# A change to a kernel

A Trainium2 kernel in raw Bass for eight cores. Each change is traced through the code before it is run; then its result is given, and at the end why.

## The inputs

From the reference program:

~~~python
kernel_name = 'mk_sandwich_d1_jaxref_2048_a8a6bc'
def setup_inputs(seed: int = 0):
    np.random.seed(seed)
    _w = jnp.asarray
    def _L0_attn_setup():
        import jax, jax.numpy as jnp
        import numpy as np
        HEADS = 16
        key = jax.random.key(seed)
        ks = jax.random.split(key, 5)
        B, T, D = (2, 2048, 2048)
        s = 0.02
        return {'x': jax.random.normal(ks[0], (B, T, D), dtype=jnp.float32), 'Wq': jax.random.normal(ks[1], (D, D), dtype=jnp.float32) * s, 'Wk': jax.random.normal(ks[2], (D, D), dtype=jnp.float32) * s, 'Wv': jax.random.normal(ks[3], (D, D), dtype=jnp.float32) * s, 'Wo': jax.random.normal(ks[4], (D, D), dtype=jnp.float32) * s}
    _L0_attn_in = _L0_attn_setup()
    def _L0_ffn_setup():
        import jax, jax.numpy as jnp
        import numpy as np
        HIDDEN = 2048
        INTER = 5632
        B, S = (2, 2048)
        def _ternary(key, shape):
            return jax.random.randint(key, shape, -1, 2).astype(jnp.float32)
        key = jax.random.key(seed)
        ks = jax.random.split(key, 7)
        x = jax.random.normal(ks[0], (B, S, HIDDEN), dtype=jnp.float32)
        gate_w = _ternary(ks[1], (INTER, HIDDEN))
        up_w = _ternary(ks[2], (INTER, HIDDEN))
        down_w = _ternary(ks[3], (HIDDEN, INTER))
        gate_s = jax.random.uniform(ks[4], (INTER,), minval=0.01, maxval=0.1, dtype=jnp.float32)
        up_s = jax.random.uniform(ks[5], (INTER,), minval=0.01, maxval=0.1, dtype=jnp.float32)
        down_s = jax.random.uniform(ks[6], (HIDDEN,), minval=0.01, maxval=0.1, dtype=jnp.float32)
        return {'x': x, 'gate_w': gate_w, 'up_w': up_w, 'down_w': down_w, 'gate_s': gate_s, 'up_s': up_s, 'down_s': down_s}
    _L0_ffn_in = _L0_ffn_setup()
    _d = {
        "L0_attn_x": _L0_attn_in["x"],
        "L0_attn_Wq": _L0_attn_in["Wq"],
        "L0_attn_Wk": _L0_attn_in["Wk"],
        "L0_attn_Wv": _L0_attn_in["Wv"],
        "L0_attn_Wo": _L0_attn_in["Wo"],
        "L0_ffn_gate_w": _L0_ffn_in["gate_w"],
        "L0_ffn_up_w": _L0_ffn_in["up_w"],
        "L0_ffn_down_w": _L0_ffn_in["down_w"],
        "L0_ffn_gate_s": _L0_ffn_in["gate_s"],
        "L0_ffn_up_s": _L0_ffn_in["up_s"],
        "L0_ffn_down_s": _L0_ffn_in["down_s"],
    }
    _x0 = _d["L0_attn_x"]
    _d["L0_attn_x"] = jax.random.normal(jax.random.fold_in(jax.random.key(seed), 1), (4, 4096, 2048), dtype=_x0.dtype)
    del _x0
    return _d
~~~

## The kernel

This version passes the check below. Parts that the changes do not touch are left out, as marked.

~~~python
import numpy as np
import concourse.bass as bass
import concourse.mybir as mybir
from concourse.bass_utils import run_bass_kernel_spmd
from contextlib import ExitStack
F32 = mybir.dt.float32
BF16 = mybir.dt.bfloat16
AF = mybir.ActivationFunctionType
ALU = mybir.AluOpType
D = 2048
T = 4096
H = 16
ND = 16
NI = 44
NIG = 11
INTER = 5632
INV_SQRT_T = 1.0 / 64.0
EPS = 1e-5
NT = 32
NA = 18
class Side:
    def __init__(self, k):
        self.k = k
        if k == 0:
            self.own = list(range(NA))
            self.order = list(range(NT))
            self.blocks = [(4, 4), (8, 4), (12, 4), (16, 2), (0, 4)]
            self.npe = {4: 1, 8: 2, 12: 2, 16: 2, 0: 0}
            self.cols = False
            self.lag = {4: 2, 8: 2, 12: 1, 16: 0, 0: 2}
            self.ffn = [4, 4, 4, 3, 3]
            self.npt = 6
            self.q_from = 6
            self.q_gap = 1
            self.q_pre = 2
            self.q_cap = 8.0
            self.o_gap = 2
        else:
            self.own = list(range(NA, NT))
            self.order = self.own + list(range(NA))
            self.blocks = [(18, 4), (22, 4), (26, 4), (30, 2)]
            self.npe = {18: 4, 22: 4, 26: 4, 30: 2}
            self.cols = True
            self.lag = {18: 5, 22: 5, 26: 5, 30: 5}
            self.ffn = [4, 4, 3, 3]
            self.npt = 7
            self.q_from = 30
            self.q_gap = 2
            self.q_pre = 1
            self.q_cap = 4.0
            self.o_gap = 0
        self.keys = list(range(self.own[-1] + 1))
        self.tail = [t for t in self.order if t not in self.keys]
        self.n_own = len(self.own)
        self.t_own = 128 * self.n_own
        self.chunks = []
        for own, tiles in ((True, self.own), (False, [t for t in self.keys if t not in self.own])):
            for n in range(0, len(tiles), 4):
                self.chunks.append((own, n, tiles[n], len(tiles[n:n + 4])))
        self.col = {t0: (t0 - self.own[0]) for t0, n in self.blocks}
SIDES = (Side(0), Side(1))
NOUT = 128 * max(sd.n_own for sd in SIDES)
ENGS = ("sync", "tensor", "vector", "scalar", "gpsimd")
DMAQ = ("qc",) + tuple(f"qx{i}" for i in range(3)) + ("qw0", "qw1") \
    + ("qcd", "qs0", "qs1", "qs2", "qs3", "qk0", "qk1", "qv0", "qv1", "qwq0", "qwq1", "qcast") \
    + tuple(f"qwo{i}" for i in range(4)) + tuple(f"qr{i}" for i in range(3)) \
# ... lines 67 to 69 left out
SEMS = ("pe", "dve", "act", "pool") + DMAQ
class Rec:
    def __init__(self):
        self.items = {e: [] for e in ENGS}
        self.cnt = {s: 0 for s in SEMS}
        self.common = {e: 0 for e in ENGS}
        self.seen = {e: {} for e in ENGS}
    def wait(self, eng, ev):
        if ev is None:
            return
        sem, val = ev
        if val <= 0 or self.seen[eng].get(sem, 0) >= val:
            return
        self.seen[eng][sem] = val
        self.items[eng].append(("w", sem, val))
    def op(self, eng, fn, waits=(), inc=None):
        for ev in waits:
            self.wait(eng, ev)
        amt = 0
        if inc is not None:
            amt = 16 if inc in DMAQ else 1
            self.cnt[inc] += amt
        self.items[eng].append(("o", fn, inc, amt))
        return (inc, self.cnt[inc]) if inc else None
    def mark(self, sem):
        return (sem, self.cnt[sem])
    def split(self):
        self.common = {e: len(self.items[e]) for e in ENGS}
class Ctx:
    pass
def build_nc():
    nc = bass.Bass("TRN2", target_bir_lowering=False)
    dts = {}
    for name, shape, dt, kind in [
        ("x", [T, D], F32, "ExternalInput"),
        ("wq", [H, 128, 16 * 128], F32, "ExternalInput"),
        ("wk", [4, 128, 16 * 512], F32, "ExternalInput"),
        ("wv", [4, 128, 16 * 512], F32, "ExternalInput"),
        ("wo", [D, D], F32, "ExternalInput"),
# ... lines 109 to 127 left out
    ]:
        dts[name] = nc.dram_tensor(name, shape, dt, kind=kind)
# ... lines 130 to 132 left out
    def small(name, shape, dt):
        nonlocal off
        n = shape[1] * (4 if dt == F32 else 2)
        t = nc.alloc_sbuf_tensor_at(name, shape, dt, offset=off)
        off += (n + 31) // 32 * 32
        return t
    sh.one = []
# ... lines 140 to 165 left out
    A = nc.alloc_sbuf_tensor_at
# ... lines 167 to 171 left out
    sh.ps = [nc.alloc_psum_tensor(f"ps{i}", [128, 1024], F32) for i in range(4)]
    progs = []
    for sd in SIDES:
        c = Ctx()
        c.nc, c.d, c.sd, c.r = nc, dts, sd, Rec()
# ... lines 177 to 183 left out
    with ExitStack() as stack:
        for name in SEMS:
            sems[name] = stack.enter_context(nc.semaphore(name))
        with nc.Block() as blk:
            def mk(ename):
                def emit(E, items):
                    for it in items:
                        if it[0] == "w":
                            E.wait_ge(sems[it[1]], it[2])
                        else:
                            inst = it[1](E)
                            if it[2] is not None:
                                inst.then_inc(sems[it[2]], it[3])
                def f(E):
                    n = progs[0].r.common[ename]
                    assert n == progs[1].r.common[ename]
                    emit(E, progs[0].r.items[ename][:n])
                    side = E.value_load(dts["side"].ap())
                    with E.If(side < 1):
                        emit(E, progs[0].r.items[ename][n:])
                    with E.Else():
                        emit(E, progs[1].r.items[ename][n:])
# ... lines 206 to 212 left out
def layout(c, base):
    nc, sd = c.nc, c.sd
    kk = sd.k
    def A(name, shape, dt, offset):
        return nc.alloc_sbuf_tensor_at(f"{name}_{kk}", shape, dt, offset=base + offset)
    K = 1024
    TK = 128 * len(sd.keys)
# ... lines 220 to 239 left out
    c.xown = A("xown", [128, ND * sd.t_own], BF16, offset=0)
# ... lines 241 to 259 left out
    c.wqh = [A(f"wqh{i}", [128, 16 * 128], BF16, offset=o_wq + i * 4096) for i in range(2)]
    c.qh = [A(f"qh{i}", [128, sd.t_own], BF16, offset=o_q + i * 2 * sd.t_own) for i in range(2)]
# ... lines 262 to 284 left out
def bank(c, i):
    return c.ps[i // 2][:, (i % 2) * 512:(i % 2) * 512 + 512]
def dma(c, eng, sem, out_ap, in_ap, waits=()):
    return c.r.op(eng, lambda E: E.dma_start(out_ap, in_ap), waits=waits, inc=sem)
def mm(c, out, lhsT, rhs, start, stop, waits=(), inc=False):
    return c.r.op("tensor", lambda E: E.matmul(out, lhsT, rhs, start=start, stop=stop),
                  waits=waits, inc="pe" if inc else None)
def tp(c, out, in_, waits=(), inc=False):
    return c.r.op("tensor", lambda E: E.transpose(out, in_, c.idn[:]),
                  waits=waits, inc="pe" if inc else None)
def vop(c, name, *args, waits=(), **kw):
    return c.r.op("vector", lambda E: VEC[name](E, *args, **kw), waits=waits, inc="dve")
def sop(c, name, *args, waits=(), **kw):
    return c.r.op("scalar", lambda E: ACT[name](E, *args, **kw), waits=waits, inc="act")
def pop(c, name, *args, waits=(), **kw):
    return c.r.op("gpsimd", lambda E: VEC[name](E, *args, **kw), waits=waits, inc="pool")
VEC = {
    "copy": lambda E, o, i: E.tensor_copy(o, i),
# ... lines 303 to 311 left out
ACT = {
# ... lines 313 to 315 left out
def evac(c, which, out, in_, waits):
    if which == "act":
        return sop(c, "copy", out, in_, waits=waits)
    return vop(c, "copy", out, in_, waits=waits)
def cast_list(c):
    d = c.d
# ... lines 322 to 331 left out
        for hf in range(2):
# ... lines 333 to 337 left out
def next_cast(c, waits):
    if c.casts:
        o, i = c.casts.pop(0)
        c.ev_cast = dma(c, "gpsimd", "qcast", o, i, waits=waits)
def phase_a(c):
    d, r, sd = c.d, c.r, c.sd
# ... lines 344 to 351 left out
    e0 = r.mark("pool")
    pop(c, "memset", c.ebig[:, 31:32], 1.0, waits=[e0])
    ev_const = pop(c, "memset", c.ebig[:, 63:64], 1.0, waits=[e0])
    ev_w = {}
    ev_x = {}
    def load_x(t):
        w = [ev_apply[t - 3]] if t >= 3 else []
        ev_x[t] = dma(c, "sync", f"qx{t % 3}", c.xst[t % 3][:],
                      d["x"].ap()[t * 128:(t + 1) * 128, :], waits=w)
# ... lines 361 to 372 left out
    r.split()
    sop(c, "act", c.lva[1][:], c.eps[:], AF.Ln, waits=[ev_const])
    def stats(t):
        if t >= NT:
# ... lines 377 to 386 left out
        e = sop(c, "act", c.lva[b][:], c.mva[b][:, 1:2], AF.Ln, bias=c.eps[:, 0:1],
                waits=[e, ev_const])
        ev_rs[t] = sop(c, "act", c.rsa[b][:], c.lva[b][:], AF.Exp, scale=-0.5, waits=[e])
    stats(0)
    ev_idn = vop(c, "copy", c.idn[:], c.idf[:], waits=[ev_cf])
    ev_ind = vop(c, "copy", c.ind[:], c.indf[:], waits=[ev_cf])
    c.ev_ind = ev_ind
    def apply(t):
# ... lines 395 to 408 left out
    if sd.tail:
        pop(c, "memset", c.xsum[:], 0.0)
        pop(c, "memset", c.nms[:], 0.0)
        ev_zero = pop(c, "memset", c.sbig[:], 0.0)
    def turn(t, hf):
        b = t % 2
        ob = bank(c, 4 + hf).bitcast(BF16)
        for jj in range(8):
            j = hf * 8 + jj
            w = []
            if jj == 0:
                w = [ev_apply[t], ev_idn] + ([ev_xl[(t - 1, hf)]] if t >= 1 else [])
            e = tp(c, ob[:, jj * 128:(jj + 1) * 128], c.xn[b][:, j * 128:(j + 1) * 128],
                   waits=w, inc=(jj == 7))
        ev_tp[t] = e
        dst = c.xown if t < sd.n_own else c.xoth
        tt = t if t < sd.n_own else t - sd.n_own
        ov = dst[:].rearrange("p (j t) -> p j t", j=16)[:, hf * 8:hf * 8 + 8, tt * 128:(tt + 1) * 128]
        ev_xl[(t, hf)] = sop(c, "copy", ov, ob.rearrange("p (j t) -> p j t", j=8), waits=[e])
    ev_pb = [None] * 4
    ev_store = [None] * 4
    ev_vsmm = [None] * 4
    ct = {"tile": 0, "unit": 0}
    c.ev_kv = {}
    pend = []
    skips = [gt + i for own, t0, gt, nt in sd.chunks for i in range(nt) if gt + i > sd.own[0]]
    def flush_vsum():
        while pend:
            pend.pop(0)()
    vbank = [7 if sd.tail else 6, 6, 6, 6]
    def proj_tile(kind, g, cc, i, slot, who):
        own, t0, gt, nt = sd.chunks[cc]
        p0 = t0 if own else sd.n_own + t0
        pb = ct["tile"] % 4
        ct["tile"] += 1
        w512 = c.wres[1 if kind == "k" else 0]
        src, st = (c.xown, sd.t_own) if own else (c.xoth, 128 * NA)
        W = nt * 128
        for j in range(ND):
            w = []
            if j == 0:
                w = [ev_w[f"{kind}{g}"], ev_pb[pb], ev_xl[(p0 + (nt - 1 if kind == "k" else i), 1)]]
            xs = src[:, j * st + t0 * 128:j * st + t0 * 128 + W]
            if kind == "k":
                e = mm(c, bank(c, pb)[:, 0:W], w512[:, j * 512 + i * 128:j * 512 + (i + 1) * 128], xs,
                       start=(j == 0), stop=(j == ND - 1), waits=w, inc=(j == ND - 1))
            else:
                e = mm(c, bank(c, pb), xs[:, i * 128:(i + 1) * 128], w512[:, j * 512:(j + 1) * 512],
                       start=(j == 0), stop=(j == ND - 1), waits=w, inc=(j == ND - 1))
        flush_vsum()
        w = [e, ev_store[slot], ev_vsmm[slot], ev_idn, ev_ind]
        if slot >= 2:
            w.append(ev_apply[max(t for t in range(NT) if t % 3 == 2)])
        if kind == "k":
            ev = evac(c, who, c.stg[slot][:, i * W:(i + 1) * W], bank(c, pb)[:, 0:W], w)
        else:
            sv = c.stg[slot][:, 0:4 * W].rearrange("p (h t) -> p h t", h=4)[:, :, i * 128:(i + 1) * 128]
            ev = evac(c, who, sv, bank(c, pb).rearrange("p (h t) -> p h t", h=4), w)
            u = gt + i
            first, fin = u == skips[0], u == skips[-1] and not sd.tail
            m = 64 if sd.tail else 128
            def vsum(u=u, sv=sv, ev=ev, slot=slot, first=first, fin=fin):
                w = [ev, ev_const] + ([c.ev_vs] if first else [])
                ev_vsmm[slot] = mm(c, bank(c, vbank[g])[0:m, :], c.ebig[:, 31 - u:31 - u + m], sv, start=first,
                                   stop=fin, waits=w, inc=True)
            if u in skips:
                pend.append(vsum)
        ev_pb[pb] = ev
        return ev
    hh = {"n": 0, "idx": 0}
    done_ln = []
    n_step = 2 * n_key + len(sd.tail)
    def pace(idx):
        if not sd.tail:
            return idx + 6
        n = int(1.3 * idx) + 6
        return n if n <= 2 * n_key else 2 * n_key + int(0.6 * (idx - (2 * n_key - 6) / 1.3))
    def ln_steps(upto):
        while hh["n"] < min(upto, n_step):
            n = hh["n"]
            hh["n"] += 1
            if n < 2 * n_key:
                turn_next(n)
            else:
                t = n_key + n - 2 * n_key
                stats(t + 2)
                apply(t + 1)
    def proj_unit(kind, g, cc):
        slot = ct["unit"] % (4 if hh["n"] == n_step else 2)
        ct["unit"] += 1
        own, t0, gt, nt = sd.chunks[cc]
        W = nt * 128
        p0 = t0 if own else sd.n_own + t0
        evs = []
        for i in range(nt if kind == "v" else 4):
            need = 2 * (p0 + (i + 1 if kind == "v" else nt)) if g == 0 else 0
            ln_steps(need if hh["idx"] < 4 else max(need, pace(hh["idx"])))
            hh["idx"] += 1
            who = "act" if i % 2 == 0 else "dve"
            evs.append(proj_tile(kind, g, cc, i, slot, who))
        scr = d["kscr" if kind == "k" else "vscr"].ap()
        ev_store[slot] = dma(
            c, "scalar", f"qs{slot}",
            scr[g * 4:(g + 1) * 4, :, gt * 128:gt * 128 + W].rearrange("h p t -> p h t"),
            c.stg[slot][:, 0:4 * W].rearrange("p (h t) -> p h t", h=4), waits=evs)
        c.ev_kv.setdefault((kind, g), {})[slot] = ev_store[slot]
    def tail_parts():
        ln_steps(n_step)
        e = sop(c, "act", c.xsum[:], c.xsum[:], AF.Identity, bias=c.nms[:, 0:1], waits=[r.mark("dve")])
        e1 = vop(c, "copy", c.xhi[:], c.xsum[:], waits=[e])
        c.ev_xparts = vop(c, "tt", c.xlo[:], c.xsum[:], c.xhi[:], ALU.subtract, waits=[e1])
    def tail_sum():
        o = bank(c, 4)
        for j in range(ND):
            f = slice(j * 128, (j + 1) * 128)
            mm(c, o[:, j:j + 1], c.xhi[:, f], c.onesb[:, 0:1], start=True, stop=False,
               waits=[c.ev_xparts, ev_const, ev_xl[(n_key - 1, 0)]] if j == 0 else ())
            e = mm(c, o[:, j:j + 1], c.xlo[:, f], c.onesb[:, 0:1], start=False, stop=True, inc=True)
        B = c.sbig[:].rearrange("p (k q) -> p q k", q=64)
        e = vop(c, "copy", B[:, NA, 0:16], o[:, 0:16], waits=[e, ev_zero])
        e = vop(c, "tt", B[:, NA, 16:32], o[:, 0:16], B[:, NA, 0:16], ALU.subtract, waits=[e])
        c.ev_lump = vop(c, "copy", B[:, NA + 32, :], B[:, NA, :], waits=[e])
    def lump(g):
        for k in range(32):
            j = k % 16
            mm(c, bank(c, vbank[g])[0:64, :], c.sbig[:, k * 64:(k + 1) * 64],
               c.wres[0][:, j * 512:(j + 1) * 512], start=False, stop=(k == 31),
               waits=[c.ev_lump, ev_w[f"v{g}"]] if k == 0 else (), inc=(k == 31))
    def vsum_out(g):
        flush_vsum()
        if sd.tail:
            lump(g)
        e = r.mark("pe")
        cols = slice(g * 512, (g + 1) * 512)
        ob = bank(c, vbank[g])
        e1 = vop(c, "copy", c.vs[:, cols], ob[0:64, :], waits=[e])
        c.ev_vs = vop(c, "tt", c.vs[32:64, cols], ob[32:64, :], c.vs[32:64, cols],
                      ALU.subtract, waits=[e1])
    c.ev_vs = None
    def turn_next(H_):
        t, hf = H_ // 2, H_ % 2
# ... lines 550 to 562 left out
    for cc in range(nch):
# ... lines 564 to 569 left out
    for g in range(1, 4):
        ev_w[f"v{g}"] = dma(c, "gpsimd", "qw0", c.wres[0][:], d["wv"].ap()[g], waits=[r.mark("pe")])
        for cc in range(nch - 2 if g == 1 else 0, nch):
            if g > 1 and cc % 2 == 1:
                next_cast(c, [r.mark("pe")])
            proj_unit("k", g - 1, cc)
        ev_w[f"k{g}"] = dma(c, "gpsimd", "qw1", c.wres[1][:], d["wk"].ap()[g], waits=[r.mark("pe")])
        for cc in range(nch):
            if cc % 2 == 1:
# ... lines 579 to 585 left out
        if g == 1:
            c.ev_ln1 = [ev_apply[NT - 1], ev_xl[(n_key - 1, 1)]]
            c.ev_wq0 = [dma(c, "gpsimd", f"qwq{h}", c.wqh[h][:], d["wq"].ap()[h], waits=c.ev_ln1)
                        for h in range(2)]
        c.ev_v3 = r.mark("pe")
    if sd.tail:
        ev_w["v0"] = dma(c, "gpsimd", "qw0", c.wres[0][:], d["wv"].ap()[0], waits=[c.ev_v3])
    for cc in range(nch):
# ... lines 594 to 601 left out
def block_units(t0, nt, npe):
    W = 128 * nt
# ... lines 604 to 608 left out
    else:
        m = t0 % per
        parts = [(t0 - m + n, 0, n * 256, 256) for n in range(m)]
        parts += [(t0, 0, m * 256, 256), (t0 + 1, 128, (m + 1) * 256, 128)]
        diag = [(parts, (m + 1) * 256 + 128, (m * 256, 256))]
    nd = len(full) - npe
    units = [(p, 1024, None, False) for p in full[:min(1, nd)]]
    units += [(p, n, m, not full) for p, n, m in diag]
    units += [(p, 1024, None, False) for p in full[1:nd]]
    units += [(p, 1024, None, True) for p in full[max(nd, 0):]]
    return units
def phase_b(c):
    d, r, sd = c.d, c.r, c.sd
    TO = sd.t_own
    TK = 128 * len(sd.keys)
    NPT = sd.npt
    width = [128 * nt for t0, nt in sd.blocks]
    ev_kl, ev_vl, ev_wq = {}, {}, {}
    ev_head_end = {}
    def load_kv(h):
        s = h % 2
        g = h // 4
        w = [e for kind in "kv" for e in c.ev_kv[(kind, g)].values()]
        if h == 0:
            w += c.ev_ln1
        elif h == 1:
            w += [c.ev_v3]
        else:
            w += [ev_head_end[h - 2]]
        ev_kl[h] = dma(c, "sync", f"qk{s}", c.kh[s][:], d["kscr"].ap()[h][:, 0:TK], waits=w)
        ev_vl[h] = dma(c, "sync", f"qv{s}", c.vh[s][:], d["vscr"].ap()[h][:, 0:TK])
    def load_wq(h):
        s = h % 2
        w = [ev_qlast[h - 2]]
        ev_wq[h] = dma(c, "gpsimd", f"qwq{s}", c.wqh[s][:], d["wq"].ap()[h], waits=w)
    ev_qlast = {}
    ev_q = {}
    st = {"qbank": c.ev_vs}
    pend = []
    def q_ops(h):
        s = h % 2
        ops = []
        for n, (t0, nt) in enumerate(sd.blocks):
            q0 = 128 * (t0 - sd.own[0])
            q1 = q0 + 128 * nt
            for j in range(ND):
                def one(n=n, q0=q0, q1=q1, j=j):
                    w = []
                    if j == 0:
                        w = [ev_wq[h], st["qbank"], c.ev_xown]
                    e = mm(c, bank(c, 7)[:, 0:q1 - q0], c.wqh[s][:, j * 128:(j + 1) * 128],
                           c.xown[:, j * TO + q0:j * TO + q1],
                           start=(j == 0), stop=(j == ND - 1), waits=w, inc=(j == ND - 1))
                    if j < ND - 1:
                        return
                    if n == len(sd.blocks) - 1:
                        ev_qlast[h] = e
                        if h + 2 < H:
                            load_wq(h + 2)
                    def take():
                        we = [e] + ([ev_head_end[h - 2]] if h >= 2 else c.ev_stores)
                        st["qbank"] = sop(c, "copy", c.qh[s][:, q0:q1], bank(c, 7)[:, 0:q1 - q0], waits=we)
                        ev_q[(h, n)] = st["qbank"]
                    pend.append(take)
                ops.append((one, nt / 4.0, j == 0, j == ND - 1))
        return ops
    def flush_q():
        while pend:
            pend.pop(0)()
    c.ev_xown = c.ev_ln1[1]
    load_kv(0)
    load_kv(1)
    ev_zbank = c.ev_vs
    if sd.cols:
        for h in range(H):
            e = mm(c, bank(c, 6)[:, h * sd.n_own:(h + 1) * sd.n_own], c.vs[:, h * 128:(h + 1) * 128],
                   c.ind[:, 0:sd.n_own], start=True, stop=True, waits=[c.ev_vs, c.ev_ind], inc=(h == H - 1))
        ev_zbank = vop(c, "copy", c.vskip[:], bank(c, 6)[:, 0:H * sd.n_own], waits=[e] + c.ev_stores)
    ev_wq.update(enumerate(c.ev_wq0))
    fill = q_ops(0)
    for _ in range(sd.q_pre):
        for _ in range(ND):
            fill.pop(0)[0]()
        flush_q()
    blocks = [(h, n) for h in range(H) for n in range(len(sd.blocks))]
    steps = []
    for bi, (h, n) in enumerate(blocks):
        t0, nt = sd.blocks[n]
        us = block_units(t0, nt, sd.npe[t0])
        for k, u in enumerate(us):
            steps.append((bi, h, n, k, u, k == len(us) - 1))
    N = len(steps)
    per_head = N // H
    ev_qk, ev_exp, ev_sel, ev_pvm, ev_zac, ev_zmm = {}, {}, {}, {}, {}, {}
    ev_last_pv, ev_mul, ev_fold, ev_zlo, ev_zbc, ev_rz = {}, {}, {}, {}, {}, {}
    ev_lnread = {}
    nb = len(blocks)
    all_pe = [t0 == 0 for t0, nt in sd.blocks]
    pv_step, pv_at, mul_step = [], {}, {}
    at_sum, at_ln, at_mul = {}, {}, {}
    for s, (bi, h, n, k, u, last) in enumerate(steps):
        p = max(s + 2, pv_step[-1] if s else 0)
        if k == 0 and bi >= 2:
            p = max(p, mul_step[bi - 2] + sd.o_gap)
        if len(pv_at.get(p, ())) == 2:
            p += 1
        pv_step.append(p)
        pv_at.setdefault(p, []).append(s)
        assert s < NPT or pv_step[s - NPT] <= s
        if last:
            late = sd.lag[sd.blocks[n][0]]
            if not all_pe[n]:
                at_sum.setdefault(p + late, []).append(bi)
            at_ln.setdefault(p + 1 + late, []).append(bi)
            at_mul.setdefault(p + 2 + late, []).append(bi)
            mul_step[bi] = p + 2 + late
    def S(s):
        return c.ps[s % 2]
    def by_pe(s):
        return steps[s][4][3]
    def qk(s):
        bi, h, n, k, u, last = steps[s]
        K, Q = c.kh[h % 2], c.qh[h % 2]
        o = S(s)
        q0 = 128 * (sd.blocks[n][0] - sd.own[0])
        w = [ev_kl[h], ev_q[(h, n)]]
        w += [ev_exp[s - 2]] if s >= 2 else c.ev_pb
        for m, (kt, c0, pc, pw) in enumerate(u[0]):
            ev_qk[s] = mm(c, o[:, pc:pc + pw], K[:, kt * 128:(kt + 1) * 128],
                          Q[:, q0 + c0:q0 + c0 + pw], start=True, stop=True,
                          waits=w if m == 0 else (), inc=(m == len(u[0]) - 1))
    def exp(s):
        bi, h, n, k, u, last = steps[s]
        P, o = c.pt[s % NPT], S(s)
        w = [ev_qk[s]]
        if s >= NPT:
            w += [ev_pvm[s - NPT], ev_zac.get(s - NPT), ev_zmm.get(s - NPT)]
        else:
            w += [c.ev_a_pe, c.ev_vs]
        ev_exp[s] = sop(c, "act", P[:, 0:u[1]], o[:, 0:u[1]], AF.Exp, scale=INV_SQRT_T, waits=w)
        ev_sel[s] = ev_exp[s]
        if u[2]:
            a, st_ = u[2]
            v = P[:, a:a + 2 * st_].rearrange("p (a b) -> p a b", a=2)[:, :, 0:128]
            ev_sel[s] = pop(c, "causal", v, [[0, 2], [1, 128]], c.one, waits=[ev_exp[s]])
    def skipped(n):
        t0, nt = sd.blocks[n]
        return c.ind[:, sd.col[t0]:sd.col[t0] + nt].unsqueeze(2).to_broadcast([64, nt, 128])
    def pv(s):
        bi, h, n, k, u, last = steps[s]
        V, P = c.vh[h % 2], c.pt[s % NPT]
        W = width[n]
        o = bank(c, 4 + bi % 2)
        w = []
        if k == 0:
            w = [ev_mul[bi - 2]] if bi >= 2 else [c.ev_ln1[1]]
            if not sd.cols:
                mm(c, o[:, 0:W], c.vs[:, h * 128:(h + 1) * 128], skipped(n),
                   start=True, stop=False, waits=w + [c.ev_vs, c.ev_ind])
        for m, (kt, c0, pc, pw) in enumerate(u[0]):
            fin = m == len(u[0]) - 1
            ev_pvm[s] = mm(c, o[:, c0:c0 + pw], V[:, kt * 128:(kt + 1) * 128], P[:, pc:pc + pw],
                           start=(sd.cols and k == 0 and m == 0), stop=(last and fin),
                           waits=w + [ev_sel[s], ev_vl[h]] if m == 0 else (), inc=fin)
        if last:
            ev_last_pv[bi] = ev_pvm[s]
            if n == len(sd.blocks) - 1:
                ev_head_end[h] = ev_pvm[s]
    z_open = {}
    def zmm(s):
        bi, h, n, k, u, last = steps[s]
        P = c.pt[s % NPT]
        W = width[n]
        zb = bank(c, 6)
        w = [ev_sel[s], ev_lnread[bi - 1] if bi >= 1 else c.ev_vs]
        if all_pe[n] and k == 0:
            mm(c, zb[:, 0:W], c.c64[:], skipped(n), start=True, stop=False, waits=w + [c.ev_ind])
            z_open[bi] = True
        for m, (kt, c0, pc, pw) in enumerate(u[0]):
# ... lines 788 to 794 left out
    def zcols(bi, us):
        W = width[blocks[bi][1]]
        parts = [(s, p[2]) for s in us for p in steps[s][4][0]]
        assert len(parts) % 4 == 0
        for i, (s, pc) in enumerate(parts):
            j = i % 4
            ev_zmm[s] = r.op("tensor", lambda E, j=j, s=s, pc=pc, i=i: E.matmul(
                bank(c, 6)[32 * j:32 * j + 32, 0:W], c.ones32[:], c.pt[s % NPT][:, pc:pc + W],
                start=(i < 4), stop=(i >= len(parts) - 4), tile_position=(0, 32 * j)),
                waits=[ev_sel[s], ev_lnread[bi - 1] if bi >= 1 else ev_zbank],
                inc="pe" if i == len(parts) - 1 or parts[i + 1][0] != s else None)
    def zbc(bi):
        W = width[blocks[bi][1]]
        zb = bank(c, 6)[:, 0:W]
        mm(c, zb, c.onesb[:], c.zhi[:, 0:W], start=sd.cols, stop=False, waits=[ev_zlo[bi]])
        ev_zbc[bi] = mm(c, zb, c.onesb[:], c.zlo[:, 0:W], start=False, stop=True, inc=True)
    def zacc(s):
        bi, h, n, k, u, last = steps[s]
        P, Z = c.pt[s % NPT], c.zad
        W = width[n]
        e = [ev_sel[s], r.mark("dve")]
        if k == 0:
            cn = c.cnt[:, n * 8:(n + 1) * 8].unsqueeze(2).to_broadcast([128, 8, 128])
            ev_zac[s] = vop(c, "tt", Z[:].rearrange("p (a b) -> p a b", a=8), cn,
                            P[:].rearrange("p (a b) -> p a b", a=8), ALU.add, waits=e + [c.ev_c])
            return
        runs = []
        for m, (kt, c0, pc, pw) in enumerate(u[0]):
            z0 = m * W + c0
            if runs and runs[-1][0] + runs[-1][2] == z0 and runs[-1][1] + runs[-1][2] == pc:
                runs[-1][2] += pw
            else:
                runs.append([z0, pc, pw])
        for z0, pc, pw in runs:
            ev_zac[s] = vop(c, "tt", Z[:, z0:z0 + pw], Z[:, z0:z0 + pw], P[:, pc:pc + pw], ALU.add,
                            waits=e)
    def combine(bi):
        Z = c.zad
        W = width[blocks[bi][1]]
        half = 512
        while half >= W:
            o = c.zr if sd.cols and half == W else Z
            w = [r.mark("dve")]
            ev_fold[bi] = vop(c, "tt", o[:, 0:half], Z[:, 0:half], Z[:, half:2 * half], ALU.add, waits=w)
            half //= 2
    def split(bi):
        W = width[blocks[bi][1]]
        Z, e = c.zad, ev_fold[bi]
        if sd.cols:
            Z = c.zr
            u = end_unit[bi]
            e = vop(c, "tt", Z[:, 0:W], Z[:, 0:W], bank(c, 6)[:, 0:W], ALU.add, waits=[e, ev_zmm[u]])
        w = [e] + [ev_zbc[b] for b in (bi - 1, bi - 2) if b in ev_zbc]
        e = vop(c, "copy", c.zhi[:, 0:W], Z[:, 0:W], waits=w)
        ev_zlo[bi] = vop(c, "tt", c.zlo[:, 0:W], Z[:, 0:W], c.zhi[:, 0:W], ALU.subtract, waits=[e])
    def lnexp(bi):
        W = width[blocks[bi][1]]
        w = [ev_zbc[bi]] + ([ev_mul[bi - 1]] if bi >= 1 else [])
        ev_lnread[bi] = sop(c, "act", c.rz[:, 0:W], bank(c, 6)[:, 0:W], AF.Ln, waits=w)
        ev_rz[bi] = sop(c, "act", c.rz[:, 0:W], c.rz[:, 0:W], AF.Exp, scale=-1.0, waits=[ev_lnread[bi]])
    def mul(bi):
        h, n = blocks[bi]
        W = width[n]
        a0 = h * TO + 128 * (sd.blocks[n][0] - sd.own[0])
        if sd.cols:
            for t in range(sd.blocks[n][1]):
                x = h * sd.n_own + sd.blocks[n][0] - sd.own[0] + t
                q = slice(t * 128, (t + 1) * 128)
                ev_mul[bi] = vop(c, "stt", c.aall[:, a0 + t * 128:a0 + (t + 1) * 128],
                                 bank(c, 4 + bi % 2)[:, q], c.vskip[:, x:x + 1], c.rz[:, q], ALU.add, ALU.mult,
                                 waits=[ev_rz[bi], ev_last_pv[bi], c.ev_a_pe, ev_zbank])
            return
        ev_mul[bi] = vop(c, "tt", c.aall[:, a0:a0 + W], bank(c, 4 + bi % 2)[:, 0:W], c.rz[:, 0:W],
                         ALU.mult, waits=[ev_rz[bi], ev_last_pv[bi], c.ev_a_pe])
    z_at = {}
    for s in range(N):
        if all_pe[steps[s][2]]:
            z_at.setdefault(pv_step[s] + 2, []).append(s)
    def passes(s):
        return sum(p[3] for p in steps[s][4][0]) / 512.0
    share = 0.25 if sd.cols else 1.0
    end_unit = {steps[s][0]: s for s in range(N)}
    mean = (sum(2 * passes(s) + (share * passes(s) if by_pe(s) else 0) for s in range(per_head))
            + ND * sum(nt for t0, nt in sd.blocks) / 4.0) / per_head
    first_step = {}
    for s in range(N):
        first_step.setdefault((steps[s][1], steps[s][2]), s)
    fs = {"credit": 0.0, "next": (0, sd.q_pre), "free": 0}
    def pop_fill(s):
        f, cost, first, last = fill.pop(0)
        f()
        if last:
            fs["free"] = s + sd.q_gap
            h, n = fs["next"]
            fs["next"] = (h, n + 1) if n + 1 < len(sd.blocks) else (h + 1, 0)
        return cost
    for s in range(N + 12):
        if s < N:
            bi, h, n, k, u, last = steps[s]
            if s % per_head == sd.q_from and h + 1 < H:
                fill.extend(q_ops(h + 1))
            if s % per_head == 0 and h >= 1:
                next_cast(c, [r.mark("pe")])
                if sd.k == 0:
                    next_cast(c, [r.mark("pe")])
            qk(s)
        work = passes(s) if s < N else 0
        for p in pv_at.get(s, ()):
            pv(p)
            work += passes(p)
            if by_pe(p) and not all_pe[steps[p][2]]:
                if not sd.cols:
                    zmm(p)
                    work += passes(p)
                elif steps[p][5]:
                    b = steps[p][0]
                    us = [q for q in range(p - 8, p + 1) if q >= 0 and steps[q][0] == b and by_pe(q)]
                    zcols(b, us)
                    work += share * sum(passes(q) for q in us)
        for p in z_at.get(s, ()):
            zmm(p)
            work += passes(p)
        for b in at_sum.get(s, ()):
            zbc(b)
        if s < N and s % per_head == 2 and 1 <= h < H - 1:
            load_kv(h + 1)
        fs["credit"] = min(fs["credit"] + mean - work, sd.q_cap)
        while fill and ((fs["credit"] > 0 and (not fill[0][2] or s >= fs["free"]))
                        or first_step[fs["next"]] <= s + 4):
            fs["credit"] -= pop_fill(s)
            if pend and fill and first_step[fs["next"]] <= s + 4:
                flush_q()
        for b in at_mul.get(s, ()):
            mul(b)
        if s < N:
            exp(s)
        flush_q()
        for b in at_ln.get(s, ()):
            lnexp(b)
        if 1 <= s < N + 1 and not by_pe(s - 1):
            zacc(s - 1)
            if by_pe(s):
                combine(steps[s][0])
                if not sd.cols:
                    split(steps[s][0])
        for p in pv_at.get(s, ()):
            if sd.cols and steps[p][5]:
                split(steps[p][0])
    while c.casts:
        next_cast(c, [])
    c.ev_q_done = ev_qlast[H - 1]
    c.ev_head14 = ev_head_end[H - 2]
    c.ev_b_pe = r.mark("pe")
    c.ev_b_dve = r.mark("dve")
    c.ev_b_act = r.mark("act")
    c.ev_b_pool = r.mark("pool")
    c.ev_mulof = {}
    for i, (t0, nt) in enumerate(sd.blocks):
        for t in range(nt):
            c.ev_mulof[t0 + t - sd.own[0]] = ev_mul[nb - len(sd.blocks) + i]
    c.ev_exp_last = ev_exp[N - 1]
def phase_w(c):
    d, r, sd = c.d, c.r, c.sd
    TO = sd.t_own
    tiles = [t0 + t - sd.own[0] for t0, nt in sd.blocks for t in range(nt)]
    NW = len(tiles)
    c.tiles = tiles
    place = [(b, k) for b, m in enumerate(sd.ffn) for k in range(m)]
    c.first = [place.index((b, 0)) for b in range(len(sd.ffn))]
    ev_wo = []
    for ds in range(4):
# ... lines 966 to 985 left out
    def ring(n, ds):
        return (4 * n + ds + 2) % 6
# ... lines 988 to 1003 left out
    def post(n):
        s2, s3 = n % 2, n % 3
        t = tiles[n]
        X = c.xy[s3]
        for ds in range(4):
            vop(c, "bn", c.bna[s2][:, ds * 6:(ds + 1) * 6], bank(c, ring(n, ds)), waits=[ev_mm[(n, ds)]])
        e = vop(c, "agg", c.mva[s2][:], c.bna[s2][:], waits=[r.mark("dve")])
        e1 = sop(c, "act", c.lva[s2][:], c.mva[s2][:, 1:2], AF.Ln, bias=c.eps[:, 0:1], waits=[e])
        e1 = sop(c, "act", c.rsa[s2][:], c.lva[s2][:], AF.Exp, scale=-0.5, waits=[e1])
        e2 = vop(c, "stt", c.nma[s2][:], c.mva[s2][:, 0:1], -1.0, c.rsa[s2][:], ALU.mult, ALU.mult,
                 waits=[e1])
        e3 = sop(c, "act", X[:], X[:], AF.Identity, bias=c.nma[s2][:, 0:1], waits=[e2, ev_xl[n]])
        for ds in range(4):
            sl = slice(ds * 512, (ds + 1) * 512)
# ... lines 1018 to 1025 left out
        e = vop(c, "agg", c.mvb[s2][:], c.bnb[s2][:], waits=[r.mark("dve")])
        e1 = sop(c, "act", c.lvb[s2][:], c.mvb[s2][:, 1:2], AF.Ln, bias=c.eps[:, 0:1], waits=[e])
        e1 = sop(c, "act", c.rsb[s2][:], c.lvb[s2][:], AF.Exp, scale=-0.5, waits=[e1])
        w = [e1, e] + ([ev_tp[n - 2]] if n >= 2 else [c.ev_q_done])
        ev_z[n] = vop(c, "ts", c.zn[s2][:], X[:], c.mvb[s2][:, 0:1], c.rsb[s2][:, 0:1],
                      ALU.subtract, ALU.mult, waits=w)
    def turn(n):
        s2 = n % 2
        t = tiles[n]
        for hf in range(2):
# ... lines 1036 to 1044 left out
            w = [e, ev_zst.get(n - 2)]
            ev_ev[(n, hf)] = sop(c, "copy", c.zst[s2][:, hf * 1024:(hf + 1) * 1024], ob, waits=w)
        blk, k = place[n]
        ev_zst[n] = dma(c, "scalar", f"qzs{s2}",
# ... lines 1049 to 1075 left out
def phase_c(c):
    d, r, sd = c.d, c.r, c.sd
    NB = len(sd.ffn)
    L = c.NW - 1
# ... lines 1080 to 1082 left out
    def slot_free(i):
        n = max(n for n in range(c.NW) if n % 3 == i)
        return [c.ev_yst[n], c.ev_zw[n], c.ev_w_pe]
    def load_slab(k):
        if k >= len(slabs) or k in ev_slab:
            return
        b, ig, n = slabs[k]
        s = k % 3
        w = [ev_slab_done[k - 3]] if k >= 3 else [c.ev_w_pe]
        ev_slab[k] = dma(c, "sync", f"qg{s}", c.slab[s][:], d[n + "c"].ap()[ig], waits=w)
    def load_dp(k):
        if k >= NB * 44 or k in ev_dp:
            return
        s = k % 5
        if k >= 5:
            w = [ev_dp_done[k - 5]]
        else:
            w = [c.ev_w_pe, c.ev_zst[L - 1], c.ev_zst[L], c.ev_tpw[L]]
        kk = k % 44
        ds, q = kk // 11, kk % 11
        ev_dp[k] = dma(c, "sync", f"qd{s}", c.dp[s][:],
                       d["dwc"].ap()[ds][:, q * 2048:(q + 1) * 2048], waits=w)
    def load_zt(b):
        if b >= NB:
            return
        last = c.first[b] + sd.ffn[b] - 1
        w = [c.ev_zst[last - 1], c.ev_zst[last], c.ev_w_pe]
        if b >= 2:
            w.append(ev_up_done[b - 2])
        if b == 1:
            w += [c.ev_zst[L - 1], c.ev_zst[L], c.ev_tpw[L]]
        n = 2048 * sd.ffn[b]
        c.ev_zt[b] = dma(c, "sync", f"qz{b % 2}", c.zt[b % 2][:, 0:n], d["zscr"].ap()[b][:, 0:n], waits=w)
# ... lines 1116 to 1122 left out
    ev_hall_free = c.ev_w_pe
    ev_dsb = None
    ev_fst = [None] * 4
    plain = ([0, 1, 2, 3], [4, 5, 6, 7])
    last = [c.ring(L, ds) for ds in range(4)]
    free = [b for b in range(6) if b not in last]
    first_banks = (free + last[:2], last[2:] + [6, 7])
    if sd.k == 0:
        load_zt(0)
# ... lines 1132 to 1136 left out
    def last_quarter(b, ev_dr, ev_yr):
        W = 128 * sd.ffn[b]
        nt = sd.ffn[b]
        for t in range(nt):
            F = c.fall[:, t * D:(t + 1) * D]
            Y = c.yr[t]
            row = c.tiles[c.first[b] + t]
            for i in range(NI):
                part, off = (0, i * 512) if i < 32 else (1, (i - 32) * 512)
                w = [ev_bank[4 + t]] if i == 0 else []
                if t == 0:
                    w.append(ev_dr[part])
                e = mm(c, bank(c, 4 + t), c.hall[:, i * W + t * 128:i * W + (t + 1) * 128],
                       c.dr[part][:, off:off + 512], start=(i == 0), stop=(i == NI - 1),
                       waits=w, inc=(i == NI - 1))
            ev = vop(c, "tt", F[:, 1536:2048], bank(c, 4 + t), c.dsb[:, 1536:2048], ALU.mult,
                     waits=[e, ev_dsb, ev_fst[t]])
            ev = vop(c, "bn", c.bn4[:, t * 24 + 18:t * 24 + 24], F[:, 1536:2048], waits=[ev])
            mv, lv, rs = c.mv4[:, 2 * t:2 * t + 2], c.lv4[:, t:t + 1], c.rs4[:, t:t + 1]
            ev = vop(c, "agg", mv, c.bn4[:, t * 24:(t + 1) * 24], waits=[ev])
            e1 = sop(c, "act", lv, mv[:, 1:2], AF.Ln, bias=c.eps[:, 0:1], waits=[ev])
            e1 = sop(c, "act", rs, lv, AF.Exp, scale=-0.5, waits=[e1])
            e2 = vop(c, "stt", c.nma[t % 2][:], mv[:, 0:1], -1.0, rs, ALU.mult, ALU.mult, waits=[e1])
            for hf in range(2):
                sl = slice(hf * 1024, (hf + 1) * 1024)
                e3 = sop(c, "act", Y[:, sl], Y[:, sl], AF.Identity, bias=c.nma[t % 2][:, 0:1],
                         waits=[e2, ev_yr[t]])
                e4 = vop(c, "stt", F[:, sl], F[:, sl], rs, Y[:, sl], ALU.mult, ALU.add, waits=[e3])
                ev = dma(c, "sync", f"qf{t}", d["out"].ap()[row * 128:(row + 1) * 128, sl], F[:, sl],
                         waits=[e4])
            ev_out.append(ev)
    for b in range(NB):
        nt = sd.ffn[b]
        W = 128 * nt
        f0 = c.first[b]
        lastb = b == NB - 1
        ev_dr, ev_yr = [None] * 2, [None] * nt
        early = range(0, 4) if b % 2 == 1 else range(8, 11)
        def load_dr(q, ev):
            part, o = (0, q) if q < 8 else (1, q - 8)
            ev_dr[part] = dma(c, "sync", f"qdr{part}", c.dr[part][:, o * 2048:(o + 1) * 2048],
                              d["dwc"].ap()[3][:, q * 2048:(q + 1) * 2048], waits=[ev])
        def load_yr(t):
            ev_yr[t] = dma(c, "sync", f"qf{t}", c.yr[t][:], d["yscr"].ap()[c.tiles[f0 + t]],
                           waits=[ev_up_done[b], c.ev_yst[f0 + t]])
        for ig in range(NIG):
            k = 2 * (b * NIG + ig)
            gb, ub = first_banks if b == 0 and ig == 0 else plain
            for jj in range(4):
                for j in range(ND):
                    w = []
                    if j == 0:
                        w = [c.ev_zt[b], ev_slab[k], ev_bank[gb[jj]]]
                    e = mm(c, bank(c, gb[jj])[:, 0:W], c.slab[k % 3][:, j * 512 + jj * 128:j * 512 + (jj + 1) * 128],
                           c.zt[b % 2][:, j * W:(j + 1) * W],
                           start=(j == 0), stop=(j == ND - 1), waits=w, inc=(j == ND - 1))
                it = ig * 4 + jj
                w = [e, ev_sg[jj]]
                if b == 0 and ig == 0:
                    w += slot_free(2)
                ev_silu[jj] = sop(c, "act", c.sg[jj][:, 0:W], bank(c, gb[jj])[:, 0:W], AF.Silu,
                                  scale=c.gs2[:, it:it + 1], waits=w)
                ev_bank[gb[jj]] = ev_silu[jj]
# ... lines 1200 to 1207 left out
            for jj in range(4):
                for j in range(ND):
# ... lines 1210 to 1212 left out
                    e = mm(c, bank(c, ub[jj])[:, 0:W],
                           c.slab[(k + 1) % 3][:, j * 512 + jj * 128:j * 512 + (jj + 1) * 128],
                           c.zt[b % 2][:, j * W:(j + 1) * W],
                           start=(j == 0), stop=(j == ND - 1), waits=w, inc=(j == ND - 1))
                it = ig * 4 + jj
                ev_h[it] = vop(c, "stt", c.hall[:, it * W:(it + 1) * W], bank(c, ub[jj])[:, 0:W],
# ... lines 1219 to 1290 left out
        var = c.mv4[:, 0:2 * nt].rearrange("p (t k) -> p t k", k=2)[:, :, 1:2].rearrange("p t k -> p (t k)")
        e1 = sop(c, "act", c.lv4[:, 0:nt], var, AF.Ln, bias=c.eps[:, 0:1], waits=[em])
        e1 = sop(c, "act", c.rs4[:, 0:nt], c.lv4[:, 0:nt], AF.Exp, scale=-0.5, waits=[e1])
        for t in range(nt):
            F = c.fall[:, t * D:(t + 1) * D]
# ... lines 1296 to 1298 left out
            for hf in range(2):
# ... lines 1300 to 1302 left out
                el = dma(c, "gpsimd", f"qyl{hf}", c.yl[hf][:],
                         d["yscr"].ap()[row][:, hf * 1024:(hf + 1) * 1024], waits=w)
                FF = c.fall[:, t * D + hf * 1024:t * D + (hf + 1) * 1024]
                ev_ya[n] = pop(c, "tt", FF, FF, c.yl[hf][:], ALU.add, waits=[el, ea])
            ev_fst[t] = dma(c, "gpsimd", f"qo{t}", d["out"].ap()[row * 128:(row + 1) * 128, :], F,
                            waits=[ev_ya[n - 1], ev_ya[n]])
    for e in ev_out:
        r.wait("sync", e)
_NC_CACHE = {}
def kernel(L0_attn_x, L0_attn_Wq, L0_attn_Wk, L0_attn_Wv, L0_attn_Wo,
# ... lines 1313 to 1315 left out
    x = np.asarray(L0_attn_x, dtype=f)
    def cols(w, n):
        w = np.asarray(w, dtype=f)
        return np.ascontiguousarray(
            w.reshape(16, 128, -1, n).transpose(2, 1, 0, 3)).reshape(-1, 128, 16 * n)
# ... lines 1321 to 1333 left out
    for sd in SIDES:
        after = np.zeros((32, NA), dtype=f)
# ... lines 1336 to 1338 left out
        for n, (t0, nt) in enumerate(sd.blocks):
            col = after.sum(0)[t0 - sd.own[0]:t0 - sd.own[0] + nt]
            cnt[n] = np.tile(col * nt / 8.0, 8 // nt)
# ... lines 1342 to 1347 left out
    for core in range(8):
        b, k = core // 2, core % 2
        rows = np.concatenate([np.arange(128 * t, 128 * t + 128) for t in SIDES[k].order])
        in_maps.append(dict(x=np.ascontiguousarray(x[b][rows]), wq=wq, wk=wk, wv=wv, wo=wo, gw=gw, uw=uw, dw=dw,
                            gs2=gs2, us2=us2, dsb=dsb, ident=ident, ind=tabs[k][0], cnt=tabs[k][1],
                            side=np.array([[k]], dtype=np.int32)))
    res = run_bass_kernel_spmd(nc, in_maps, core_ids=list(range(8)))
    out = np.empty((4, T, D), dtype=f)
    for core in range(8):
        b, sd = core // 2, SIDES[core % 2]
# ... lines 1358 to 1360 left out
~~~

## The check

Each version is built for the chip and then run in the instruction-level simulator with its race detector on. The run must end, and the outputs must be finite and agree with the reference within bounds. A version can fail by a data race, a semaphore race, a deadlock, NaN or inf, wrong values, a read of memory that it has not written, or a refusal by the build. The simulator fills memory that was never written with NaN and refuses most reads of bytes that still belong to an earlier tile.

## Change 1, to the kernel above

~~~diff
--- before.py
+++ after.py
@@ -32,6 +32,7 @@
             self.npt = 6
             self.q_from = 6
             self.q_gap = 1
+            self.q_w = 4
             self.q_pre = 2
             self.q_cap = 8.0
             self.o_gap = 2
@@ -41,11 +42,12 @@
             self.blocks = [(18, 4), (22, 4), (26, 4), (30, 2)]
             self.npe = {18: 4, 22: 4, 26: 4, 30: 2}
             self.cols = True
-            self.lag = {18: 5, 22: 5, 26: 5, 30: 5}
+            self.lag = {18: 4, 22: 4, 26: 4, 30: 4}
             self.ffn = [4, 4, 3, 3]
             self.npt = 7
-            self.q_from = 30
-            self.q_gap = 2
+            self.q_from = 24
+            self.q_gap = 0
+            self.q_w = 2
             self.q_pre = 1
             self.q_cap = 4.0
             self.o_gap = 0
@@ -436,7 +438,7 @@
         while pend:
             pend.pop(0)()
     vbank = [7 if sd.tail else 6, 6, 6, 6]
-    def proj_tile(kind, g, cc, i, slot, who):
+    def proj_tile(kind, g, cc, i, slot, who, amid=None):
         own, t0, gt, nt = sd.chunks[cc]
         p0 = t0 if own else sd.n_own + t0
         pb = ct["tile"] % 4
@@ -446,6 +448,8 @@
         W = nt * 128
         for j in range(ND):
             w = []
+            if j == ND // 2 and amid:
+                amid()
             if j == 0:
                 w = [ev_w[f"{kind}{g}"], ev_pb[pb], ev_xl[(p0 + (nt - 1 if kind == "k" else i), 1)]]
             xs = src[:, j * st + t0 * 128:j * st + t0 * 128 + W]
@@ -503,9 +507,10 @@
         for i in range(nt if kind == "v" else 4):
             need = 2 * (p0 + (i + 1 if kind == "v" else nt)) if g == 0 else 0
             ln_steps(need if hh["idx"] < 4 else max(need, pace(hh["idx"])))
+            amid = (lambda n=need + 2: ln_steps(n)) if hh["idx"] < 3 else None
             hh["idx"] += 1
             who = "act" if i % 2 == 0 else "dve"
-            evs.append(proj_tile(kind, g, cc, i, slot, who))
+            evs.append(proj_tile(kind, g, cc, i, slot, who, amid))
         scr = d["kscr" if kind == "k" else "vscr"].ap()
         ev_store[slot] = dma(
             c, "scalar", f"qs{slot}",
@@ -643,34 +648,38 @@
         ev_wq[h] = dma(c, "gpsimd", f"qwq{s}", c.wqh[s][:], d["wq"].ap()[h], waits=w)
     ev_qlast = {}
     ev_q = {}
-    st = {"qbank": c.ev_vs}
+    st = {"qbank": [c.ev_vs, c.ev_vs], "piece": 0}
     pend = []
     def q_ops(h):
         s = h % 2
         ops = []
-        for n, (t0, nt) in enumerate(sd.blocks):
-            q0 = 128 * (t0 - sd.own[0])
-            q1 = q0 + 128 * nt
+        pieces = [(n, t, min(sd.q_w, nt)) for n, (t0, nt) in enumerate(sd.blocks) for t in range(0, nt, sd.q_w)]
+        for p, (n, t, k) in enumerate(pieces):
+            q0 = 128 * (sd.blocks[n][0] - sd.own[0] + t)
+            q1 = q0 + 128 * k
+            half = st["piece"] % 2 if sd.q_w == 2 else 0
+            st["piece"] += 1
+            ob = bank(c, 7)[:, half * 256:half * 256 + 128 * k]
             for j in range(ND):
-                def one(n=n, q0=q0, q1=q1, j=j):
+                def one(n=n, p=p, q0=q0, q1=q1, j=j, ob=ob, half=half):
                     w = []
                     if j == 0:
-                        w = [ev_wq[h], st["qbank"], c.ev_xown]
-                    e = mm(c, bank(c, 7)[:, 0:q1 - q0], c.wqh[s][:, j * 128:(j + 1) * 128],
-                           c.xown[:, j * TO + q0:j * TO + q1],
+                        w = [ev_wq[h], st["qbank"][half], c.ev_xown]
+                    e = mm(c, ob, c.wqh[s][:, j * 128:(j + 1) * 128], c.xown[:, j * TO + q0:j * TO + q1],
                            start=(j == 0), stop=(j == ND - 1), waits=w, inc=(j == ND - 1))
                     if j < ND - 1:
                         return
-                    if n == len(sd.blocks) - 1:
+                    if p == len(pieces) - 1:
                         ev_qlast[h] = e
                         if h + 2 < H:
                             load_wq(h + 2)
                     def take():
                         we = [e] + ([ev_head_end[h - 2]] if h >= 2 else c.ev_stores)
-                        st["qbank"] = sop(c, "copy", c.qh[s][:, q0:q1], bank(c, 7)[:, 0:q1 - q0], waits=we)
-                        ev_q[(h, n)] = st["qbank"]
+                        st["qbank"][half] = sop(c, "copy", c.qh[s][:, q0:q1], ob, waits=we)
+                        ev_q[(h, n)] = st["qbank"][half]
                     pend.append(take)
-                ops.append((one, nt / 4.0, j == 0, j == ND - 1))
+                last = j == ND - 1
+                ops.append((one, k / 4.0, j == 0, last, last and t + k == sd.blocks[n][1]))
         return ops
     def flush_q():
         while pend:
@@ -687,9 +696,12 @@
     ev_wq.update(enumerate(c.ev_wq0))
     fill = q_ops(0)
     for _ in range(sd.q_pre):
-        for _ in range(ND):
-            fill.pop(0)[0]()
-        flush_q()
+        done = False
+        while not done:
+            f, cost, first, last, done = fill.pop(0)
+            f()
+            if last:
+                flush_q()
     blocks = [(h, n) for h in range(H) for n in range(len(sd.blocks))]
     steps = []
     for bi, (h, n) in enumerate(blocks):
@@ -879,12 +891,13 @@
     first_step = {}
     for s in range(N):
         first_step.setdefault((steps[s][1], steps[s][2]), s)
-    fs = {"credit": 0.0, "next": (0, sd.q_pre), "free": 0}
+    fs = {"credit": 0.0, "next": (0, sd.q_pre), "free": 0, "pe": 0.0, "act": 0.0, "exp": [0.0, 0.0]}
     def pop_fill(s):
-        f, cost, first, last = fill.pop(0)
+        f, cost, first, last, block = fill.pop(0)
         f()
         if last:
             fs["free"] = s + sd.q_gap
+        if block:
             h, n = fs["next"]
             fs["next"] = (h, n + 1) if n + 1 < len(sd.blocks) else (h + 1, 0)
         return cost
@@ -899,6 +912,8 @@
                     next_cast(c, [r.mark("pe")])
             qk(s)
         work = passes(s) if s < N else 0
+        fs["pe"] = max(fs["pe"], fs["exp"][-2] + 0.8) + work
+        scores = fs["pe"]
         for p in pv_at.get(s, ()):
             pv(p)
             work += passes(p)
@@ -918,18 +933,30 @@
             zbc(b)
         if s < N and s % per_head == 2 and 1 <= h < H - 1:
             load_kv(h + 1)
+        fs["pe"] += work - (passes(s) if s < N else 0)
         fs["credit"] = min(fs["credit"] + mean - work, sd.q_cap)
+        while (sd.cols and fill and (not fill[0][2] or s >= fs["free"]) and fs["credit"] > -sd.q_cap
+               and fs["pe"] + 0.5 < fs["exp"][-1] + 0.8):
+            cost = pop_fill(s)
+            fs["credit"] -= cost
+            fs["pe"] += cost
         while fill and ((fs["credit"] > 0 and (not fill[0][2] or s >= fs["free"]))
                         or first_step[fs["next"]] <= s + 4):
-            fs["credit"] -= pop_fill(s)
+            cost = pop_fill(s)
+            fs["credit"] -= cost
+            fs["pe"] += cost
             if pend and fill and first_step[fs["next"]] <= s + 4:
                 flush_q()
         for b in at_mul.get(s, ()):
             mul(b)
         if s < N:
             exp(s)
+            fs["act"] = max(fs["act"], scores + 1.5) + 0.4 + 2.1 * passes(s)
+            fs["exp"] = [fs["exp"][-1], fs["act"]]
+        fs["act"] += (0.6 + 0.45 * sd.q_w) * len(pend)
         flush_q()
         for b in at_ln.get(s, ()):
+            fs["act"] += 5.5 * width[blocks[b][1]] / 512.0
             lnexp(b)
         if 1 <= s < N + 1 and not by_pe(s - 1):
             zacc(s - 1)
~~~

### Trace

1. The hunks in order.
- Side 0 gains `q_w = 4`.
- Side 1: `lag` 5 to 4, `q_from` 30 to 24, `q_gap` 2 to 0, `q_w = 2`.
- `proj_tile` gains `amid`, called at `j == ND // 2`, inside the accumulation into `bank(c, pb)`.
- `proj_unit` builds `amid = ln_steps(need + 2)` for `idx < 3`; this touches `turn` (banks 4 and 5, `xown`, `ev_xl`).
- `q_ops`: blocks become pieces; the output `ob` is a column range of bank 7; `st["qbank"]` is one event per half; tuples have five fields.
- The pre-fill loop runs until `done`.
- `fs` gains time estimates; `pop_fill` advances `next` on `block`.
- The main loop gains the estimate updates and a new `while` that pops fill for `sd.cols`.

2. `amid`. With v first, `need` is 2, 4, 6 for i = 0, 1, 2, so `amid` runs `ln_steps(4)`, `(6)`, `(8)`. At idx 0, steps n = 2, 3 are emitted after matmul j = 7. The steps keep their sequence, since `hh["n"]` only counts up. Does a transpose break the open group? `turn` writes `bank(c, 4 + hf)`; the group is in `pb = ct["tile"] % 4`, banks 0 to 2. The Trainium skill, "PSUM — Partial Sum Buffer", states that a 2-byte transpose clears the written bits of its own bank. That bank differs from the group's, so the sum continues. The transposes wait on `ev_apply[t]`, `ev_idn` and `ev_xl[(t - 1, hf)]`, none of which depends on the open group's evacuation. `w = []` and `e` are local to `proj_tile`. `turn_next`, `apply` and the first chunk loop are partly left out, so the v-first order is assumed and their remaining waits are not traced.

3. Side 0 in `q_ops`. `range(0, nt, 4)` gives t = 0 only, and k = min(4, nt) = nt. `half = 0`, and `ob = bank(c, 7)[:, 0:128 * nt]`. The `block` flag equals `last`, because t + k = nt. Every first matmul waits on `st["qbank"][0]`, the previous copy. The pre-fill pops 16 operations and flushes, twice. The new `while` is gated by `sd.cols`. Side 0 emits the same stream as before.

4. Side 1 pieces. Blocks (18,4), (22,4), (26,4), (30,2) give seven pieces: (0,0,2), (0,2,2), (1,0,2), (1,2,2), (2,0,2), (2,2,2), (3,0,2). `q0` runs 0, 256, ..., 1536, and the last `q1` is 1792 = 128 × 14 = `t_own`. Halves for head 0 are 0,1,0,1,0,1,0; head 1 starts at piece count 7, half 1. `ob` is columns 0:256 or 256:512 of bank 7, within its 512 fp32 columns, on all 128 partitions. For blocks 0 to 2, `ev_q[(h, n)]` ends as the copy of the second piece, the higher `act` count.

5. Pre-fill on side 1, `q_pre = 1`.
- Piece 0, j = 0: waits `ev_wq[0]`, `st["qbank"][0]` = `c.ev_vs`, `c.ev_xown`. Sixteen matmuls write bank 7, columns 0:256; the last raises `pe` to some value e0.
- `last` is true and `done` is false (0 + 2 ≠ 4). `flush_q()` emits `sop(c, "copy", c.qh[0][:, 0:256], ob, waits=we)` with `we = [e0] + c.ev_stores`. Its event goes to `st["qbank"][0]`.
- Piece 1, j = 0: waits `st["qbank"][1]`, still `c.ev_vs`, a `dve` event that `Rec.wait` drops as already seen by `tensor`. `ev_wq[0]` and `c.ev_xown` were also seen. The matmul carries no wait and writes bank 7, columns 256:512.

Is the ScalarE read of columns 0:256 ordered against the TensorE writes of columns 256:512? The copy is released by e0, and piece 1's matmuls follow e0's matmul directly on the tensor queue. No `act` wait lies between them. The copy does not wait for piece 1's last matmul either, because that event exists only after the copy is recorded. The two accesses are unordered in both directions.

6. Does the disjoint column range make this harmless? The same PSUM page states that a TensorE write and a ScalarE read on one bank and quadrant collide even at disjoint columns, raise `PSUM_COLLISION`, and give the reader wrong data; semaphores must guard by bank and quadrant, not by address. Both accesses span all four quadrants of bank 7. In the passing kernel the line `w = [ev_wq[h], st["qbank"], c.ev_xown]` made every new group wait for the one preceding copy out of bank 7. The change replaces it by a wait for the copy two pieces back. This is a PSUM bank conflict, present in the recorded program on each core with `side` 1.

7. Written bits in bank 7. Piece 1's `start=True` clears the bits of the whole bank, but piece 0's group is finished and only bits are cleared, so its data stays. `fill` is popped in order, so two groups are never open together. Values are sound on this point.

8. Later pieces. A later piece waits by its own event on the copy two pieces back, while the copy of the piece before it reads the other half: the same conflict again, up to the last piece of head 15. Can a half be overwritten before its `take` is recorded? That needs three pieces touched in one step with no flush: the end of piece p, all 16 operations of p+1, and the start of p+2. With `q_gap = 0`, `s >= fs["free"]` no longer blocks. Each operation costs 2/4 = 0.5, so a whole piece costs 8.0. Credit is capped at 4.0 and the new loop stops at -4.0, a span of 8.0, or 16 pops. Seventeen or more pops would need the forced branch, which flushes after each pop while `first_step[fs["next"]] <= s + 4`. That leaves little room for an overwrite, and it would come after step 5.

9. `q_from = 24`. `take` for head h+1 needs `ev_head_end[h - 1]`, recorded a few steps into head h, well before step 24. `ev_wq[h + 1]` was set by `load_wq` at the last piece of head h-1. If `fill` is non-empty after the last block of head 15, `first_step[(16, 0)]` would be missing, but `fill` is then empty and the test short-circuits. When `next` moves to (h+1, 0), `fill` refills only with `h + 1 < H`, so the key exists.

10. `lag` 4. `zbc(b)` is emitted at p+4, after `split` at step p set `ev_zlo`. `lnexp` at p+5 and `mul` at p+6 come one step earlier than before. `zcols` for the next block needs `ev_lnread[bi - 1]`, now available sooner. `mul_step` shrinks, so `pv_step` can only fall, which eases `pv_step[s - NPT] <= s`. `block_units` is partly left out, so `per_head` is not computed. The `fs` estimates are plain Python numbers; `passes(s)` is called only for `s < N`.

11. Weighing. No printed line points to a refusal at build: shapes fit and no space is added. The `amid` change and the lag change close on their waits. The certain fault is in steps 5 and 6: the ScalarE copy from bank 7, columns 0:256, and the next piece's matmuls into columns 256:512 of the same bank have no semaphore between them, and it is met in the pre-fill of `phase_b` on side 1, before any schedule-dependent overwrite. The remaining doubt is whether the race detector tracks PSUM by bank or by byte, on which the Trainium skill does not say; by byte, the version could pass. The forecast is a PSUM bank conflict reported as a data race.

Verdict before the run: it fails with a data race (chance of passing: 17 in 100).

### Result

The version failed with a data race.

~~~text
PsumBankConflict: PSUM bank conflict (core 0): Activation READ(ps3) and the earlier PE WRITE(ps3) both use PSUM bank 7, partitions 0-31, and nothing orders them: the earlier instruction is PE instruction #4964 and engine Activation is only synchronized with PE instructions through #4948.
Prior Instruction I-27197 :  PE Matmult out=[dt.float32@ps3_set+768:[[1024, 128], [1, 256]]] in=[dt.bfloat16@xown_1_148_set+27136:[[28672, 128], [1, 256]], dt.bfloat16@wqh0_1_171_set+1920:[[2048, 128], [1, 128]]] start_tensor_calc=False stop_tensor_calc=True tile_size=(128, 128) tile_position=(0, 0)  update:S[pe]++1
Current Instruction I-56202 : ACT TensorCopy out=[dt.bfloat16@qh0_1_173_set:[[1792, 128], [1, 256]]] in=[dt.float32@ps3_set+512:[[1024, 128], [1, 256]]]  update:S[act]++1
~~~

## Trying a fix

Step 5 found this fault. The prior write, `ps3` offset 768 with `xown` offset 27136 = 15 × 1792 + 256, is piece 1's last matmul; the ACT read at offset 512 is piece 0's copy. #4964 exceeds #4948 by piece 1's sixteen matmuls. The next piece must wait for the latest copy, recorded first.

~~~diff
--- before.py
+++ after.py
@@ -665,5 +665,6 @@
                     w = []
                     if j == 0:
-                        w = [ev_wq[h], st["qbank"][half], c.ev_xown]
+                        flush_q()
+                        w = [ev_wq[h], *st["qbank"], c.ev_xown]
                     e = mm(c, ob, c.wqh[s][:, j * 128:(j + 1) * 128], c.xown[:, j * TO + q0:j * TO + q1],
                            start=(j == 0), stop=(j == ND - 1), waits=w, inc=(j == ND - 1))
~~~

Every piece now records the pending copy and waits for both halves' latest copies, so no matmul enters bank 7 during a ScalarE read, even with `q_gap = 0`. Each wait names an event already recorded, so no cycle arises. An early flush needs `ev_head_end[h - 2]`, which exists by step 24. The bank layout is unchanged. The remaining risk is a fault in `amid` or `lag` that the first race hid; their printed waits look complete, so passing is likely. Chance of passing: 87 in 100.

The patched version passed the check.

The patched version passes, so the race is gone in the simulator; it was not run on a chip. The patch cures the fault: `flush_q()` records the copy before the next piece's first matmul, which waits for it. It gives up overlapping one half's copy with the other half's matmuls, the point of the two halves. The forecast's trust in `amid` rests partly on left-out lines of `apply` and `turn_next`. No run tested `amid` or `lag` alone.

## Why change 1 failed

The rule that decides the case is in the Trainium skill, "PSUM — Partial Sum Buffer": guard by bank and quadrant, not by address. A TensorE write and a ScalarE read colliding at disjoint columns raise an error and the read mostly gets wrong data, so the fault matters on a chip wherever the two overlap in time. Before the change, the single `st["qbank"]` protected these lines.

The trace in hindsight. The forecast was right, by the real cause, which steps 5 and 6 found.

Step 8 is right that the overwrite needs three pieces in one step: the end of piece p, all 16 operations of p+1 and one of p+2, at least 18 pops. Its "Seventeen or more" is only the first count past the credit span, and the conclusion stands. Its "the same conflict again, up to the last piece of head 15" is too broad: a piece that starts three or more steps after the copy is recorded follows a `qk` wait on a later `ev_exp`, which orders it behind that copy. In the patched version neither the overwrite nor the repeat conflict can arise, since each piece first records the pending copy and then waits for it.

Step 2 assumed the v-first order from left-out lines; step 10 left `per_head` open. Step 3's "Side 0 emits the same stream as before" holds for `phase_b`, not for `phase_a`: `amid` moves LayerNorm steps in `phase_a` on both sides. The doubt of step 11 is settled: the detector reports accesses of two engines to disjoint columns of one bank on the same partitions when nothing orders them.

To carry over. When a change double-buffers inside one PSUM bank by column range, check that each new matmul group is still ordered against every ScalarE or VectorE access to the same bank and quadrant, by its own wait or through another one. One event per column range does not by itself order a write to one range against a read of the other.
